# A change to a kernel

A Trainium2 kernel in Tile for eight cores. Each change is traced through the code before it is run; then its result is given, and at the end why.

## The inputs

From the reference program:

~~~python
kernel_name = 'mk_audio_tower_d1_tok_audfeat512_r4_d1231c'
~~~

The reference program's inputs, by name, type and shape, before any split over the cores:

~~~text
x: bfloat16 [32, 256, 128]
L0_tok_W: bfloat16 [640, 128]
L0_tok_b: bfloat16 [128]
L0_attn_w_qkv: bfloat16 [128, 384]
L0_attn_w_out: bfloat16 [128, 128]
L0_attn_b_out: bfloat16 [128]
L0_attn_gamma: bfloat16 [128]
L0_attn_beta: bfloat16 [128]
L0_ffn_Wr: bfloat16 [128, 8]
L0_ffn_br: bfloat16 [8]
L0_ffn_W1: bfloat16 [8, 128, 128]
L0_ffn_b1: bfloat16 [8, 128]
L0_ffn_W2: bfloat16 [8, 128, 128]
L0_ffn_b2: bfloat16 [8, 128]
~~~

## The kernel

This version passes the check below.

~~~python
import functools
import concourse.bass as bass
import concourse.tile as tile
from concourse import mybir
from concourse.libnrt import (
    PhysicalAddress,
    get_dma_mask_from_physical,
    logical_to_physical_core_id,
)
from concourse.masks import make_identity
BF = mybir.dt.bfloat16
F32 = mybir.dt.float32
ALU = mybir.AluOpType
ACTF = mybir.ActivationFunctionType
AX = mybir.AxisListType
EPS = 1e-5
NB = 4
E = 8
BIG = 1e30
def input_shard_spec():
    return {"x": (("core_a", "core_b", "hbm"), None, None)}
def route(arm):
    rank = arm.logical % 8
    src = logical_to_physical_core_id(arm.logical, arm.node_id_4, trn_type="TRN2")
    dst = logical_to_physical_core_id(arm.logical - rank, arm.node_id_4, trn_type="TRN2")
    mask = get_dma_mask_from_physical(src, dst)
    return rank, PhysicalAddress.from_phys(dst), mask
def total_from(node_id):
    t = 0
    d = logical_to_physical_core_id(0, node_id, trn_type="TRN2")
    for r in range(1, 8):
        s = logical_to_physical_core_id(r, node_id, trn_type="TRN2")
        t += bin(get_dma_mask_from_physical(s, d)).count("1")
    return t
def kernel(tc, ins, outs):
    ins = {k: v[tuple(slice(None) for _ in v.shape)] for k, v in ins.items()}
    nc = tc.nc
    out = outs[0][:, :, :]
    from contextlib import ExitStack
    with ExitStack() as es:
        cp = es.enter_context(tc.sbuf_pool(name="const", bufs=1))
        wp = es.enter_context(tc.sbuf_pool(name="work", bufs=2))
        ps_sc = es.enter_context(tc.psum_pool(name="psc", bufs=2))
        ps_mm = es.enter_context(tc.psum_pool(name="pmm", bufs=2))
        ps_pv = es.enter_context(tc.psum_pool(name="ppv", bufs=1))
        ps_y = es.enter_context(tc.psum_pool(name="py", bufs=1))
        def const(shape, dt, name):
            return cp.tile(shape, dt, name=name)
        nc.scalar.preload_act_table_set("natural_log_exp_and_others")
        xl = []
        for b in range(NB):
            t = const([128, 2, 128], BF, f"xl{b}")
            xl.append(t)
        xv = ins["x"].rearrange("b (p j) f -> b p j f", j=2)
        nc.sync.dma_start(out=xl[0][:], in_=xv[0])
        Wt = const([128, 5, 128], BF, "Wt")
        nc.scalar.dma_start(out=Wt[:], in_=ins["L0_tok_W"].rearrange("(k f) u -> f k u", f=128))
        BR = const([128, 2, 128], BF, "BR")
        nc.vector.memset(BR[:], 0.0)
        wq_raw = const([128, 384], BF, "wqraw")
        nc.sync.dma_start(out=wq_raw[:], in_=ins["L0_attn_w_qkv"][:, :])
        gb = const([128, 2], BF, "gb")
        nc.sync.dma_start(out=gb[:, 0:1], in_=ins["L0_attn_gamma"].unsqueeze(1))
        nc.sync.dma_start(out=gb[:, 1:2], in_=ins["L0_attn_beta"].unsqueeze(1))
        nc.sync.dma_start(out=BR[0:1, 0, :], in_=ins["L0_tok_b"].unsqueeze(0))
        nc.sync.dma_start(out=xl[1][:], in_=xv[1])
        wout = const([128, 128], BF, "wout")
        nc.sync.dma_start(out=wout[:], in_=ins["L0_attn_w_out"][:, :])
        bout = const([1, 128], BF, "bout")
        nc.sync.dma_start(out=bout[:], in_=ins["L0_attn_b_out"].unsqueeze(0))
        nc.sync.dma_start(out=xl[2][:], in_=xv[2])
        nc.sync.dma_start(out=xl[3][:], in_=xv[3])
        W1 = const([128, E, 128], BF, "W1")
        nc.sync.dma_start(out=W1[:], in_=ins["L0_ffn_W1"].rearrange("e h f -> h e f"))
        W2 = const([128, E, 128], BF, "W2")
        nc.sync.dma_start(out=W2[:], in_=ins["L0_ffn_W2"].rearrange("e f h -> f e h"))
        Wr = const([128, E], BF, "Wr")
        nc.sync.dma_start(out=Wr[:], in_=ins["L0_ffn_Wr"][:, :])
        brb = const([128, E], BF, "brb")
        nc.sync.dma_start(out=brb[:], in_=ins["L0_ffn_br"].partition_broadcast(128))
        b1r = const([E, E, 128], BF, "b1r")
        nc.sync.dma_start(
            out=b1r[:].rearrange("p e f -> p (e f)"),
            in_=ins["L0_ffn_b1"].rearrange("e f -> (e f)").partition_broadcast(E),
        )
        B2 = const([128, 128], BF, "B2")
        nc.gpsimd.memset(B2[:], 0.0)
        nc.sync.dma_start(out=B2[0:E, :], in_=ins["L0_ffn_b2"][:, :])
        ident = const([128, 128], BF, "ident")
        make_identity(nc, ident[:])
        E0 = const([128, 128], BF, "E0")
        nc.vector.memset(E0[:], 0.0)
        nc.vector.memset(E0[0:1, :], 1.0)
        epst = const([128, 2], F32, "epst")
        nc.vector.memset(epst[:, 0:1], EPS)
        nc.vector.memset(epst[:, 1:2], EPS * EPS)
        mask2 = const([128, 2], F32, "mask2")
        idf = const([128, 128], F32, "idf")
        nc.vector.tensor_copy(idf[:], ident[:])
        nc.vector.reduce_sum(
            out=mask2[:], in_=idf[:].rearrange("p (r s i) -> p s r i", r=4, s=2), axis=AX.XY
        )
        w8 = const([128, E], F32, "w8")
        for e in range(E):
            nc.gpsimd.memset(w8[:, e : e + 1], float(E - e))
        LB = const([128, E, 128], BF, "LB")
        nc.gpsimd.memset(LB[:], 0.0)
        nc.gpsimd.affine_select(
            out=LB[0:E, :, :], in_=b1r[:], pattern=[[-1, E], [0, 128]],
            compare_op=ALU.is_equal, fill=-BIG, base=0, channel_multiplier=1,
        )
        xT = []
        for b in range(NB):
            t = const([128, 2, 130], BF, f"xT{b}")
            nc.gpsimd.memset(t[:, :, 128:130], 0.0)
            xT.append(t)
        vaug = []
        for b in range(2):
            t = const([128, 2, 8, 17], BF, f"vaug{b}")
            nc.gpsimd.memset(t[:], 1.0)
            vaug.append(t)
        oh = []
        for g in range(2):
            t = const([128, 4, 128], BF, f"oh{g}")
            nc.gpsimd.memset(t[:], 0.0)
            oh.append(t)
        gf = const([128, 1], F32, "gf")
        nc.vector.tensor_copy(gf[:], gb[:, 0:1])
        Wg = const([128, 384], BF, "Wg")
        nc.vector.tensor_scalar(Wg[:], wq_raw[:], gf[:], None, ALU.mult)
        pb = ps_mm.tile([128, 4], F32, name="pb", tag="mm")
        nc.tensor.matmul(pb[:, 0:1], lhsT=wq_raw[:, 0:128], rhs=gb[:, 1:2], start=True, stop=True)
        nc.tensor.matmul(pb[:, 1:2], lhsT=wq_raw[:, 256:384], rhs=gb[:, 1:2], start=True, stop=True)
        bqm = const([128, 2], F32, "bqm")
        nc.vector.tensor_scalar(bqm[:], mask2[:], pb[:, 0:1], None, ALU.mult)
        bv = const([128, 1], BF, "bv")
        nc.vector.tensor_copy(bv[:], pb[:, 1:2])
        pbo = ps_mm.tile([1, 128], F32, name="pbo", tag="mm")
        nc.tensor.matmul(pbo[:], lhsT=bv[:], rhs=wout[:], start=True, stop=True)
        nc.vector.tensor_tensor(BR[0:1, 1, :], pbo[:], bout[:], ALU.add)
        hx = [const([128, 2, 128], F32, f"hx{b}") for b in range(NB)]
        h2 = [const([128, 2, 128], F32, f"h2{b}") for b in range(NB)]
        ot = [const([128, 2, 128], BF, f"ot{b}") for b in range(NB)]
        xnT = [const([128, 256], BF, f"xnT{b}") for b in range(NB)]
        x2T = [const([128, 4, 128], BF, f"x2T{g}") for g in range(2)]
        def front(b):
            tp = ps_mm.tile([128, 2, 128], BF, name="tp", tag="mm")
            for j in range(2):
                nc.tensor.transpose(tp[:, j, :], xl[b][:, j, :], ident[:])
            yield
            nc.vector.tensor_copy(xT[b][:, :, 0:128], tp[:])
            yield
            cv = ps_mm.tile([128, 2, 128], F32, name="cv", tag="mm")
            for j in range(2):
                for k in range(5):
                    par, off = (j + k) % 2, (j + k) // 2
                    nc.tensor.matmul(
                        cv[:, j, :], lhsT=xT[b][:, par, off : off + 128], rhs=Wt[:, k, :],
                        start=(k == 0), stop=False,
                    )
                nc.tensor.matmul(cv[:, j, :], lhsT=E0[:], rhs=BR[:, 0, :], start=False, stop=True)
            yield
            st = wp.tile([128, 2, 6], F32, name="st", tag="st")
            mv = wp.tile([128, 2, 2], F32, name="mv", tag="mv")
            for j in range(2):
                nc.vector.bn_stats(st[:, j, :], cv[:, j, :])
                nc.vector.bn_aggr(mv[:, j, :], st[:, j, :])
            yield
            lnv = wp.tile([128, 2, 2], F32, name="lnv", tag="lnv")
            nc.scalar.activation(lnv[:, 0, :], mv[:, :, 1], ACTF.Ln, bias=epst[:, 0:1])
            nc.scalar.activation(lnv[:, 1, :], mv[:, :, 1], ACTF.Ln, bias=epst[:, 1:2], scale=1.0 + EPS)
            rc = wp.tile([128, 2, 2], F32, name="rc", tag="rc")
            nc.scalar.activation(rc[:], lnv[:], ACTF.Exp, scale=-0.5)
            yield
            nm = wp.tile([128, 2], F32, name="nm", tag="nm")
            nc.vector.scalar_tensor_tensor(nm[:], mv[:, :, 0], -1.0, rc[:, 0, :], ALU.mult, ALU.mult)
            s1 = wp.tile([128, 2], F32, name="s1", tag="s1")
            nc.vector.tensor_scalar(s1[:], rc[:, 0, :], 1.0, None, ALU.add)
            xn = wp.tile([128, 2, 128], BF, name="xn", tag="xn")
            for j in range(2):
                nc.vector.tensor_scalar(
                    xn[:, j, :], cv[:, j, :], mv[:, j, 0:1], rc[:, 1, j : j + 1], ALU.subtract, ALU.mult
                )
                nc.scalar.activation(
                    hx[b][:, j, :], cv[:, j, :], ACTF.Identity, bias=nm[:, j : j + 1], scale=s1[:, j : j + 1]
                )
            yield
            tq = ps_mm.tile([128, 2, 128], BF, name="tq", tag="mm")
            for j in range(2):
                nc.tensor.transpose(tq[:, j, :], xn[:, j, :], ident[:])
            yield
            nc.vector.tensor_copy(xnT[b][:].rearrange("d (p j) -> d j p", j=2), tq[:])
        def attn(b):
            qk = ps_mm.tile([128, 2, 256], F32, name="qk", tag="mm")
            for i in range(2):
                nc.tensor.matmul(
                    qk[:, i, :], lhsT=Wg[:, 128 * i : 128 * i + 128], rhs=xnT[b][:], start=True, stop=True
                )
            yield
            qT = wp.tile([128, 2, 256], BF, name="qT", tag="qT")
            kT = wp.tile([128, 256], BF, name="kT", tag="kT")
            for par in range(2):
                nc.scalar.activation(
                    qT[:, par, :], qk[:, 0, :], ACTF.Identity,
                    bias=bqm[:, par : par + 1], scale=mask2[:, par : par + 1],
                )
            nc.vector.tensor_copy(kT[:], qk[:, 1, :])
            yield
            vp = ps_mm.tile([128, 2, 128], F32, name="vp", tag="mm")
            for s in range(2):
                nc.tensor.matmul(
                    vp[:, s, :], lhsT=xnT[b][:, 128 * s : 128 * s + 128], rhs=Wg[:, 256:384],
                    start=True, stop=True,
                )
            va = vaug[b % 2]
            nc.vector.tensor_copy(
                va[:, :, :, 0:16], vp[:].rearrange("p s (h i) -> p s h i", h=8)
            )
            yield
            PT = wp.tile([128, 8, 384], BF, name="PT", tag="PT")
            for r in range(4):
                yield
                sc = ps_sc.tile([128, 2, 512], F32, name="sc", tag="sc")
                rows = slice(32 * r, 32 * r + 32)
                for par in range(2):
                    nc.tensor.matmul(
                        sc[:, par, 0:256], lhsT=kT[rows, 0:128], rhs=qT[rows, par, :],
                        start=True, stop=True, tile_position=(32 * r, 0),
                    )
                    nc.tensor.matmul(
                        sc[:, par, 256:384], lhsT=kT[rows, 128:256], rhs=qT[rows, par, 128:256],
                        start=True, stop=True, tile_position=(32 * r, 0),
                    )
                nc.scalar.activation(PT[:, 2 * r : 2 * r + 2, :], sc[:, :, 0:384], ACTF.Exp, scale=0.25)
                for c0 in (0, 256):
                    nc.gpsimd.affine_select(
                        out=PT[:, 2 * r : 2 * r + 2, c0 : c0 + 128], in_=PT[:, 2 * r : 2 * r + 2, c0 : c0 + 128],
                        pattern=[[0, 2], [1, 128]], compare_op=ALU.is_ge, fill=0.0, base=0,
                        channel_multiplier=-1,
                    )
            yield
            O = ps_pv.tile([128, 2, 8, 17], F32, name="O", tag="pv")
            for h in range(8):
                nc.tensor.matmul(O[:, 0, h, :], lhsT=PT[:, h, 0:128], rhs=va[:, 0, h, :], start=True, stop=True)
                nc.tensor.matmul(O[:, 1, h, :], lhsT=PT[:, h, 128:256], rhs=va[:, 0, h, :], start=True, stop=False)
                nc.tensor.matmul(O[:, 1, h, :], lhsT=PT[:, h, 256:384], rhs=va[:, 1, h, :], start=False, stop=True)
            yield
            rl = wp.tile([128, 2, 8], F32, name="rl", tag="rl")
            nc.vector.reciprocal(rl[:], O[:, :, :, 16])
            On = wp.tile([128, 2, 8, 16], BF, name="On", tag="On")
            nc.vector.tensor_tensor(
                On[:], O[:, :, :, 0:16], rl[:].unsqueeze(3).to_broadcast([128, 2, 8, 16]), ALU.mult
            )
            yield
            to = ps_mm.tile([128, 2, 128], BF, name="to", tag="mm")
            for s in range(2):
                nc.tensor.transpose(to[:, s, :], On[:, s].rearrange("p h i -> p (h i)"), ident[:])
            yield
            OT = wp.tile([128, 256], BF, name="OT", tag="OT")
            nc.vector.tensor_copy(OT[:], to[:].rearrange("p s t -> p (s t)"))
            yield
            pj = ps_mm.tile([128, 2, 128], F32, name="pj", tag="mm")
            OTv = OT[:].rearrange("d (p j) -> d j p", j=2)
            for j in range(2):
                nc.tensor.matmul(pj[:, j, :], lhsT=OTv[:, j, :], rhs=wout[:], start=True, stop=False)
                nc.tensor.matmul(pj[:, j, :], lhsT=E0[:], rhs=BR[:, 1, :], start=False, stop=True)
            yield
            nc.vector.tensor_tensor(h2[b][:], pj[:], hx[b][:], ALU.add)
            st = wp.tile([128, 2, 6], F32, name="st2", tag="st2")
            mv = wp.tile([128, 2, 2], F32, name="mv2", tag="mv2")
            for j in range(2):
                nc.vector.bn_stats(st[:, j, :], h2[b][:, j, :])
                nc.vector.bn_aggr(mv[:, j, :], st[:, j, :])
            yield
            lnv = wp.tile([128, 2], F32, name="lnv2", tag="lnv2")
            nc.scalar.activation(lnv[:], mv[:, :, 1], ACTF.Ln, bias=epst[:, 0:1])
            rc = wp.tile([128, 2], F32, name="rc2", tag="rc2")
            nc.scalar.activation(rc[:], lnv[:], ACTF.Exp, scale=-0.5)
            yield
            x2 = wp.tile([128, 2, 128], BF, name="x2", tag="x2")
            for j in range(2):
                nc.vector.tensor_scalar(
                    x2[:, j, :], h2[b][:, j, :], mv[:, j, 0:1], rc[:, j : j + 1], ALU.subtract, ALU.mult
                )
            yield
            tx = ps_mm.tile([128, 2, 128], BF, name="tx", tag="mm")
            for j in range(2):
                nc.tensor.transpose(tx[:, j, :], x2[:, j, :], ident[:])
            yield
            nc.vector.tensor_copy(x2T[b // 2][:, 2 * (b % 2) : 2 * (b % 2) + 2, :], tx[:])
        def ffn(g):
            xt = x2T[g]
            lg = ps_mm.tile([128, 4, E], F32, name="lg", tag="mm")
            for i in range(4):
                nc.tensor.matmul(lg[:, i, :], lhsT=xt[:, i, :], rhs=Wr[:], start=True, stop=True)
            yield
            lb = wp.tile([128, 4, E], F32, name="lb", tag="lb")
            nc.vector.tensor_tensor(lb[:], lg[:], brb[:].unsqueeze(1).to_broadcast([128, 4, E]), ALU.add)
            mx = wp.tile([128, 4], F32, name="mx", tag="mx")
            nc.vector.reduce_max(out=mx[:], in_=lb[:], axis=AX.X)
            d = wp.tile([128, 4, E], F32, name="d", tag="d")
            nc.vector.tensor_tensor(d[:], lb[:], mx[:].unsqueeze(2).to_broadcast([128, 4, E]), ALU.subtract)
            yield
            ex = wp.tile([128, 4, E], F32, name="ex", tag="ex")
            nc.scalar.activation(ex[:], d[:], ACTF.Exp)
            yield
            sq = wp.tile([128, 4, E], F32, name="sq", tag="sq")
            nc.vector.scalar_tensor_tensor(
                sq[:], d[:], 0.0, w8[:].unsqueeze(1).to_broadcast([128, 4, E]), ALU.is_ge, ALU.mult
            )
            ms = wp.tile([128, 4], F32, name="ms", tag="ms")
            nc.vector.reduce_max(out=ms[:], in_=sq[:], axis=AX.X)
            nc.vector.tensor_tensor(
                oh[g][:, :, 0:E], sq[:], ms[:].unsqueeze(2).to_broadcast([128, 4, E]), ALU.is_equal
            )
            se = wp.tile([128, 4], F32, name="se", tag="se")
            nc.vector.reduce_sum(out=se[:], in_=ex[:], axis=AX.X)
            G = wp.tile([128, 4], F32, name="G", tag="G")
            nc.vector.reciprocal(G[:], se[:])
            yield
            tm = ps_mm.tile([128, 4, 128], BF, name="tm", tag="mm")
            for i in range(4):
                nc.tensor.transpose(tm[:, i, :], oh[g][:, i, :], ident[:])
            yield
            M = wp.tile([128, 4, 128], BF, name="M", tag="M")
            nc.vector.tensor_copy(M[:], tm[:])
            yield
            h1s = []
            for ep in range(4):
                yield
                hp = ps_sc.tile([128, 2, 512], F32, name="hp", tag="sc")
                for s in range(2):
                    e = 2 * ep + s
                    nc.tensor.matmul(hp[:, s, :], lhsT=W1[:, e, :], rhs=xt[:], start=True, stop=False)
                    nc.tensor.matmul(hp[:, s, :], lhsT=LB[:, e, :], rhs=M[:], start=False, stop=True)
                h1 = wp.tile([128, 2, 512], BF, name="h1", tag=f"h1{ep}")
                if ep % 2 == 0:
                    nc.scalar.activation(h1[:], hp[:], ACTF.Relu)
                else:
                    nc.vector.tensor_scalar(h1[:], hp[:], 0.0, None, ALU.max)
                h1s.append(h1)
            yield
            y = ps_y.tile([128, 4, 128], F32, name="y", tag="y")
            for i in range(4):
                nc.tensor.matmul(y[:, i, :], lhsT=M[:, i, :], rhs=B2[:], start=True, stop=False)
                for e in range(E):
                    nc.tensor.matmul(
                        y[:, i, :], lhsT=h1s[e // 2][:, e % 2, 128 * i : 128 * i + 128], rhs=W2[:, e, :],
                        start=False, stop=(e == E - 1),
                    )
            yield
            for i in range(4):
                b, j = 2 * g + i // 2, i % 2
                nc.vector.scalar_tensor_tensor(
                    ot[b][:, j, :], y[:, i, :], G[:, i : i + 1], h2[b][:, j, :], ALU.mult, ALU.add
                )
        def chain(*gens):
            for g_ in gens:
                yield from g_
                yield
        def batch(b):
            yield from front(b)
            yield
            yield from attn(b)
        OFF = [0, 7, 14, 21]
        FOFF = 2
        run = [(OFF[b], batch(b), b) for b in range(NB)]
        done = {}
        t = 0
        active = list(run)
        while active:
            for item in list(active):
                off, gen, key = item
                if t >= off:
                    try:
                        next(gen)
                    except StopIteration:
                        active.remove(item)
                        done[key] = t
                        for g in range(2):
                            if key in (2 * g, 2 * g + 1) and 2 * g in done and 2 * g + 1 in done:
                                active.append((t + 1, ffn(g), 10 + g))
            t += 1
        rv = [const([128, 7, 256], BF, f"rv{b}") for b in range(NB)]
        ov = out.rearrange("(r b) (p j) f -> b p r (j f)", b=NB, j=2)
        same = all(
            logical_to_physical_core_id(lg, 0, trn_type="TRN2") == logical_to_physical_core_id(lg, 1, trn_type="TRN2")
            for lg in range(128)
        )
        n = 128 if same else 512
        with tc.collective(
            replica_groups=[list(range(8))], shared_outs=[t[:] for t in rv], sems=NB
        ) as cc:
            for arm in tc.SwitchCoreId([mybir.EngineType.Pool, mybir.EngineType.SP], n=n):
                rank, pa, mask = route(arm)
                if rank != 0:
                    for b in range(NB):
                        cc.remote_dma(
                            rv[b][:, rank - 1, :], ot[b][:].rearrange("p j f -> p (j f)"),
                            remote_sem=cc.sems[b], pid=pa.pnc, routing_id=pa.rid, dma_engine_mask=mask,
                        )
                else:
                    cc.wait_entry_barrier(synchronizes=[t[:] for t in rv])
                    for b in range(NB):
                        nc.sync.dma_start(out=ov[b, :, 0, :], in_=ot[b][0:126].rearrange("p j f -> p (j f)"))
                    for b in range(NB):
                        cc.wait_inc(cc.sems[b], total_from(arm.node_id_4), acquire=[rv[b][:]])
                        nc.sync.dma_start(out=ov[b, :, 1:8, :], in_=rv[b][0:126])
~~~

## The check

Each version is built for the chip and then run in the instruction-level simulator with its race detector on. The run must end, and the outputs must be finite and agree with the reference within bounds. A version can fail by a data race, a semaphore race, a deadlock, NaN or inf, wrong values, a read of memory that it has not written, or a refusal by the build. The simulator fills memory that was never written with NaN and refuses most reads of bytes that still belong to an earlier tile. Tile gives a tile its slot at its first write; tiles of one tag take their slots in the order in which the code first writes them, while other ready work may be reordered; a deadlock over slots is found when the kernel is built. The race detector takes semaphore waits and drains, with what follows from them, as order. Queue order serves between TensorE's matmuls and transposes, except in the row-tile case below; on another engine it does not order a compute instruction's write after an earlier compute instruction's read, whatever the distance. It also counts as data races, when nothing orders them, two engines on one PSUM bank and 32-partition quadrant, reads included; two matmuls from different row tiles of one tiling mode into one bank and quadrant; and two Pool instructions in which different Q7 cores both read or both write the same 16 partitions, the cores being counted from each operand's start partition. A wait on an engine's compute instruction covers its earlier compute instructions. Most reads of SBUF or PSUM bytes last written under another tensor's name are refused, padding included.

## Change 1, to the kernel above

~~~diff
--- before.py
+++ after.py
@@ -41,103 +41,89 @@
         cp = es.enter_context(tc.sbuf_pool(name="const", bufs=1))
         wp = es.enter_context(tc.sbuf_pool(name="work", bufs=2))
         ps_sc = es.enter_context(tc.psum_pool(name="psc", bufs=2))
-        ps_mm = es.enter_context(tc.psum_pool(name="pmm", bufs=2))
+        ps_mm = es.enter_context(tc.psum_pool(name="pmm", bufs=3))
         ps_pv = es.enter_context(tc.psum_pool(name="ppv", bufs=1))
-        ps_y = es.enter_context(tc.psum_pool(name="py", bufs=1))
         def const(shape, dt, name):
             return cp.tile(shape, dt, name=name)
         nc.scalar.preload_act_table_set("natural_log_exp_and_others")
+        xv = ins["x"].rearrange("b (p j) f -> b p j f", j=2)
         xl = []
         for b in range(NB):
             t = const([128, 2, 128], BF, f"xl{b}")
             xl.append(t)
-        xv = ins["x"].rearrange("b (p j) f -> b p j f", j=2)
-        nc.sync.dma_start(out=xl[0][:], in_=xv[0])
-        Wt = const([128, 5, 128], BF, "Wt")
-        nc.scalar.dma_start(out=Wt[:], in_=ins["L0_tok_W"].rearrange("(k f) u -> f k u", f=128))
         BR = const([128, 2, 128], BF, "BR")
         nc.vector.memset(BR[:], 0.0)
-        wq_raw = const([128, 384], BF, "wqraw")
-        nc.sync.dma_start(out=wq_raw[:], in_=ins["L0_attn_w_qkv"][:, :])
+        E0 = const([128, 128], BF, "E0")
+        nc.vector.memset(E0[:], 0.0)
+        nc.vector.memset(E0[0:1, :], 1.0)
+        ident = const([128, 128], BF, "ident")
+        make_identity(nc, ident[:])
+        Wt = const([128, 5, 128], BF, "Wt")
+        wqkv = const([128, 384], BF, "wqkv")
         gb = const([128, 2], BF, "gb")
+        wout = const([128, 128], BF, "wout")
+        W1 = const([128, E, 128], BF, "W1")
+        W2 = const([128, E, 128], BF, "W2")
+        Wr = const([128, E], BF, "Wr")
+        brb = const([128, E], BF, "brb")
+        b1r = const([E, E, 128], BF, "b1r")
+        B2 = const([128, 128], BF, "B2")
+        nc.sync.dma_start(out=xl[0][:], in_=xv[0])
+        nc.scalar.dma_start(out=Wt[:], in_=ins["L0_tok_W"].rearrange("(k f) u -> f k u", f=128))
+        nc.sync.dma_start(out=BR[0:1, 0, :], in_=ins["L0_tok_b"].unsqueeze(0))
+        nc.sync.dma_start(out=xl[1][:], in_=xv[1])
         nc.sync.dma_start(out=gb[:, 0:1], in_=ins["L0_attn_gamma"].unsqueeze(1))
         nc.sync.dma_start(out=gb[:, 1:2], in_=ins["L0_attn_beta"].unsqueeze(1))
-        nc.sync.dma_start(out=BR[0:1, 0, :], in_=ins["L0_tok_b"].unsqueeze(0))
-        nc.sync.dma_start(out=xl[1][:], in_=xv[1])
-        wout = const([128, 128], BF, "wout")
+        nc.sync.dma_start(out=wqkv[:], in_=ins["L0_attn_w_qkv"][:, :])
+        nc.sync.dma_start(out=xl[2][:], in_=xv[2])
         nc.sync.dma_start(out=wout[:], in_=ins["L0_attn_w_out"][:, :])
-        bout = const([1, 128], BF, "bout")
-        nc.sync.dma_start(out=bout[:], in_=ins["L0_attn_b_out"].unsqueeze(0))
-        nc.sync.dma_start(out=xl[2][:], in_=xv[2])
         nc.sync.dma_start(out=xl[3][:], in_=xv[3])
-        W1 = const([128, E, 128], BF, "W1")
+        nc.sync.dma_start(out=BR[0:1, 1, :], in_=ins["L0_attn_b_out"].unsqueeze(0))
         nc.sync.dma_start(out=W1[:], in_=ins["L0_ffn_W1"].rearrange("e h f -> h e f"))
-        W2 = const([128, E, 128], BF, "W2")
-        nc.sync.dma_start(out=W2[:], in_=ins["L0_ffn_W2"].rearrange("e f h -> f e h"))
-        Wr = const([128, E], BF, "Wr")
         nc.sync.dma_start(out=Wr[:], in_=ins["L0_ffn_Wr"][:, :])
-        brb = const([128, E], BF, "brb")
         nc.sync.dma_start(out=brb[:], in_=ins["L0_ffn_br"].partition_broadcast(128))
-        b1r = const([E, E, 128], BF, "b1r")
         nc.sync.dma_start(
             out=b1r[:].rearrange("p e f -> p (e f)"),
             in_=ins["L0_ffn_b1"].rearrange("e f -> (e f)").partition_broadcast(E),
         )
-        B2 = const([128, 128], BF, "B2")
+        nc.sync.dma_start(out=W2[:], in_=ins["L0_ffn_W2"].rearrange("e f h -> f e h"))
         nc.gpsimd.memset(B2[:], 0.0)
         nc.sync.dma_start(out=B2[0:E, :], in_=ins["L0_ffn_b2"][:, :])
-        ident = const([128, 128], BF, "ident")
-        make_identity(nc, ident[:])
-        E0 = const([128, 128], BF, "E0")
-        nc.vector.memset(E0[:], 0.0)
-        nc.vector.memset(E0[0:1, :], 1.0)
         epst = const([128, 2], F32, "epst")
         nc.vector.memset(epst[:, 0:1], EPS)
         nc.vector.memset(epst[:, 1:2], EPS * EPS)
-        mask2 = const([128, 2], F32, "mask2")
-        idf = const([128, 128], F32, "idf")
-        nc.vector.tensor_copy(idf[:], ident[:])
-        nc.vector.reduce_sum(
-            out=mask2[:], in_=idf[:].rearrange("p (r s i) -> p s r i", r=4, s=2), axis=AX.XY
-        )
-        w8 = const([128, E], F32, "w8")
-        for e in range(E):
-            nc.gpsimd.memset(w8[:, e : e + 1], float(E - e))
-        LB = const([128, E, 128], BF, "LB")
-        nc.gpsimd.memset(LB[:], 0.0)
-        nc.gpsimd.affine_select(
-            out=LB[0:E, :, :], in_=b1r[:], pattern=[[-1, E], [0, 128]],
-            compare_op=ALU.is_equal, fill=-BIG, base=0, channel_multiplier=1,
-        )
         xT = []
         for b in range(NB):
             t = const([128, 2, 130], BF, f"xT{b}")
-            nc.gpsimd.memset(t[:, :, 128:130], 0.0)
+            nc.vector.memset(t[:, :, 128:130], 0.0)
             xT.append(t)
+        Wqp = const([128, 2, 4, 2, 16], BF, "Wqp")
+        nc.vector.memset(Wqp[:], 0.0)
         vaug = []
         for b in range(2):
             t = const([128, 2, 8, 17], BF, f"vaug{b}")
             nc.gpsimd.memset(t[:], 1.0)
             vaug.append(t)
-        oh = []
-        for g in range(2):
-            t = const([128, 4, 128], BF, f"oh{g}")
-            nc.gpsimd.memset(t[:], 0.0)
-            oh.append(t)
-        gf = const([128, 1], F32, "gf")
-        nc.vector.tensor_copy(gf[:], gb[:, 0:1])
-        Wg = const([128, 384], BF, "Wg")
-        nc.vector.tensor_scalar(Wg[:], wq_raw[:], gf[:], None, ALU.mult)
-        pb = ps_mm.tile([128, 4], F32, name="pb", tag="mm")
-        nc.tensor.matmul(pb[:, 0:1], lhsT=wq_raw[:, 0:128], rhs=gb[:, 1:2], start=True, stop=True)
-        nc.tensor.matmul(pb[:, 1:2], lhsT=wq_raw[:, 256:384], rhs=gb[:, 1:2], start=True, stop=True)
-        bqm = const([128, 2], F32, "bqm")
-        nc.vector.tensor_scalar(bqm[:], mask2[:], pb[:, 0:1], None, ALU.mult)
-        bv = const([128, 1], BF, "bv")
-        nc.vector.tensor_copy(bv[:], pb[:, 1:2])
-        pbo = ps_mm.tile([1, 128], F32, name="pbo", tag="mm")
-        nc.tensor.matmul(pbo[:], lhsT=bv[:], rhs=wout[:], start=True, stop=True)
-        nc.vector.tensor_tensor(BR[0:1, 1, :], pbo[:], bout[:], ALU.add)
+        gbf = const([128, 2], F32, "gbf")
+        w8 = const([128, E], F32, "w8")
+        LB = const([128, E, 128], BF, "LB")
+        oh = [const([128, 4, 128], BF, f"oh{g}") for g in range(2)]
+        def prep_attn():
+            nc.vector.tensor_copy(gbf[:], gb[:])
+            wq = wqkv[:, 0:128].rearrange("d (r s i) -> d r s i", r=4, s=2)
+            for par in range(2):
+                nc.gpsimd.tensor_copy(Wqp[:, par, :, par, :], wq[:, :, par, :])
+        def prep_ffn():
+            for e in range(E):
+                nc.gpsimd.memset(w8[:, e : e + 1], float(E - e))
+            for g in range(2):
+                nc.gpsimd.memset(oh[g][:], 0.0)
+            nc.gpsimd.memset(LB[:], 0.0)
+            nc.gpsimd.affine_select(
+                out=LB[0:E, :, :], in_=b1r[:], pattern=[[-1, E], [0, 128]],
+                compare_op=ALU.is_equal, fill=-BIG, base=0, channel_multiplier=1,
+            )
+        hs = [const([128, 2, 128], F32, f"hs{b}") for b in range(NB)]
         hx = [const([128, 2, 128], F32, f"hx{b}") for b in range(NB)]
         h2 = [const([128, 2, 128], F32, f"h2{b}") for b in range(NB)]
         ot = [const([128, 2, 128], BF, f"ot{b}") for b in range(NB)]
@@ -160,66 +146,68 @@
                     )
                 nc.tensor.matmul(cv[:, j, :], lhsT=E0[:], rhs=BR[:, 0, :], start=False, stop=True)
             yield
+            nc.scalar.activation(hs[b][:], cv[:], ACTF.Identity)
             st = wp.tile([128, 2, 6], F32, name="st", tag="st")
             mv = wp.tile([128, 2, 2], F32, name="mv", tag="mv")
             for j in range(2):
                 nc.vector.bn_stats(st[:, j, :], cv[:, j, :])
+            for j in range(2):
                 nc.vector.bn_aggr(mv[:, j, :], st[:, j, :])
             yield
             lnv = wp.tile([128, 2, 2], F32, name="lnv", tag="lnv")
             nc.scalar.activation(lnv[:, 0, :], mv[:, :, 1], ACTF.Ln, bias=epst[:, 0:1])
             nc.scalar.activation(lnv[:, 1, :], mv[:, :, 1], ACTF.Ln, bias=epst[:, 1:2], scale=1.0 + EPS)
+            yield
             rc = wp.tile([128, 2, 2], F32, name="rc", tag="rc")
             nc.scalar.activation(rc[:], lnv[:], ACTF.Exp, scale=-0.5)
             yield
+            xn = wp.tile([128, 2, 128], BF, name="xn", tag="xn")
+            for j in range(2):
+                nc.vector.tensor_scalar(
+                    xn[:, j, :], hs[b][:, j, :], mv[:, j, 0:1], rc[:, 1, j : j + 1], ALU.subtract, ALU.mult
+                )
+            yield
+            if b == 0:
+                prep_attn()
+            tq = ps_mm.tile([128, 2, 128], BF, name="tq", tag="mm")
+            for j in range(2):
+                nc.tensor.transpose(tq[:, j, :], xn[:, j, :], ident[:])
             nm = wp.tile([128, 2], F32, name="nm", tag="nm")
             nc.vector.scalar_tensor_tensor(nm[:], mv[:, :, 0], -1.0, rc[:, 0, :], ALU.mult, ALU.mult)
             s1 = wp.tile([128, 2], F32, name="s1", tag="s1")
             nc.vector.tensor_scalar(s1[:], rc[:, 0, :], 1.0, None, ALU.add)
-            xn = wp.tile([128, 2, 128], BF, name="xn", tag="xn")
-            for j in range(2):
-                nc.vector.tensor_scalar(
-                    xn[:, j, :], cv[:, j, :], mv[:, j, 0:1], rc[:, 1, j : j + 1], ALU.subtract, ALU.mult
-                )
-                nc.scalar.activation(
-                    hx[b][:, j, :], cv[:, j, :], ACTF.Identity, bias=nm[:, j : j + 1], scale=s1[:, j : j + 1]
-                )
-            yield
-            tq = ps_mm.tile([128, 2, 128], BF, name="tq", tag="mm")
-            for j in range(2):
-                nc.tensor.transpose(tq[:, j, :], xn[:, j, :], ident[:])
-            yield
-            nc.vector.tensor_copy(xnT[b][:].rearrange("d (p j) -> d j p", j=2), tq[:])
+            yield
+            nc.vector.tensor_scalar(
+                xnT[b][:].rearrange("d (p j) -> d j p", j=2), tq[:], gbf[:, 0:1], gbf[:, 1:2], ALU.mult, ALU.add
+            )
+            for j in range(2):
+                nc.gpsimd.tensor_scalar(
+                    hx[b][:, j, :], hs[b][:, j, :], s1[:, j : j + 1], nm[:, j : j + 1], ALU.mult, ALU.add
+                )
         def attn(b):
-            qk = ps_mm.tile([128, 2, 256], F32, name="qk", tag="mm")
-            for i in range(2):
-                nc.tensor.matmul(
-                    qk[:, i, :], lhsT=Wg[:, 128 * i : 128 * i + 128], rhs=xnT[b][:], start=True, stop=True
-                )
-            yield
             qT = wp.tile([128, 2, 256], BF, name="qT", tag="qT")
             kT = wp.tile([128, 256], BF, name="kT", tag="kT")
+            kp = ps_mm.tile([128, 256], F32, name="kp", tag="mm")
+            nc.tensor.matmul(kp[:], lhsT=wqkv[:, 128:256], rhs=xnT[b][:], start=True, stop=True)
+            yield
+            nc.scalar.activation(kT[:], kp[:], ACTF.Identity)
+            qp = ps_mm.tile([128, 2, 256], F32, name="qp", tag="mm")
             for par in range(2):
-                nc.scalar.activation(
-                    qT[:, par, :], qk[:, 0, :], ACTF.Identity,
-                    bias=bqm[:, par : par + 1], scale=mask2[:, par : par + 1],
-                )
-            nc.vector.tensor_copy(kT[:], qk[:, 1, :])
-            yield
+                nc.tensor.matmul(
+                    qp[:, par, :], lhsT=Wqp[:, par].rearrange("d r s i -> d (r s i)"), rhs=xnT[b][:],
+                    start=True, stop=True,
+                )
+            yield
+            nc.scalar.activation(qT[:], qp[:], ACTF.Identity)
             vp = ps_mm.tile([128, 2, 128], F32, name="vp", tag="mm")
             for s in range(2):
                 nc.tensor.matmul(
-                    vp[:, s, :], lhsT=xnT[b][:, 128 * s : 128 * s + 128], rhs=Wg[:, 256:384],
+                    vp[:, s, :], lhsT=xnT[b][:, 128 * s : 128 * s + 128], rhs=wqkv[:, 256:384],
                     start=True, stop=True,
                 )
             va = vaug[b % 2]
-            nc.vector.tensor_copy(
-                va[:, :, :, 0:16], vp[:].rearrange("p s (h i) -> p s h i", h=8)
-            )
-            yield
             PT = wp.tile([128, 8, 384], BF, name="PT", tag="PT")
-            for r in range(4):
-                yield
+            def scores(r):
                 sc = ps_sc.tile([128, 2, 512], F32, name="sc", tag="sc")
                 rows = slice(32 * r, 32 * r + 32)
                 for par in range(2):
@@ -231,13 +219,29 @@
                         sc[:, par, 256:384], lhsT=kT[rows, 128:256], rhs=qT[rows, par, 128:256],
                         start=True, stop=True, tile_position=(32 * r, 0),
                     )
-                nc.scalar.activation(PT[:, 2 * r : 2 * r + 2, :], sc[:, :, 0:384], ACTF.Exp, scale=0.25)
-                for c0 in (0, 256):
-                    nc.gpsimd.affine_select(
-                        out=PT[:, 2 * r : 2 * r + 2, c0 : c0 + 128], in_=PT[:, 2 * r : 2 * r + 2, c0 : c0 + 128],
-                        pattern=[[0, 2], [1, 128]], compare_op=ALU.is_ge, fill=0.0, base=0,
-                        channel_multiplier=-1,
-                    )
+                return sc
+            def probs(r, sc):
+                blk = PT[:, 2 * r : 2 * r + 2, :]
+                nc.scalar.activation(blk, sc[:, :, 0:384], ACTF.Exp, scale=0.25)
+                diag = blk.rearrange("p h (a c) -> p h a c", a=3)[:, :, 0:3:2, :]
+                nc.gpsimd.affine_select(
+                    out=diag, in_=diag, pattern=[[0, 2], [0, 2], [1, 128]],
+                    compare_op=ALU.is_ge, fill=0.0, base=0, channel_multiplier=-1,
+                )
+            yield
+            s0 = scores(0)
+            s1_ = scores(1)
+            nc.vector.tensor_copy(va[:, :, :, 0:16], vp[:].rearrange("p s (h i) -> p s h i", h=8))
+            yield
+            probs(0, s0)
+            yield
+            probs(1, s1_)
+            s0 = scores(2)
+            s1_ = scores(3)
+            yield
+            probs(2, s0)
+            yield
+            probs(3, s1_)
             yield
             O = ps_pv.tile([128, 2, 8, 17], F32, name="O", tag="pv")
             for h in range(8):
@@ -270,6 +274,7 @@
             mv = wp.tile([128, 2, 2], F32, name="mv2", tag="mv2")
             for j in range(2):
                 nc.vector.bn_stats(st[:, j, :], h2[b][:, j, :])
+            for j in range(2):
                 nc.vector.bn_aggr(mv[:, j, :], st[:, j, :])
             yield
             lnv = wp.tile([128, 2], F32, name="lnv2", tag="lnv2")
@@ -340,7 +345,7 @@
                     nc.vector.tensor_scalar(h1[:], hp[:], 0.0, None, ALU.max)
                 h1s.append(h1)
             yield
-            y = ps_y.tile([128, 4, 128], F32, name="y", tag="y")
+            y = ps_pv.tile([128, 4, 128], F32, name="y", tag="pv")
             for i in range(4):
                 nc.tensor.matmul(y[:, i, :], lhsT=M[:, i, :], rhs=B2[:], start=True, stop=False)
                 for e in range(E):
@@ -362,8 +367,7 @@
             yield from front(b)
             yield
             yield from attn(b)
-        OFF = [0, 7, 14, 21]
-        FOFF = 2
+        OFF = [0,4,8,12]
         run = [(OFF[b], batch(b), b) for b in range(NB)]
         done = {}
         t = 0
@@ -381,6 +385,8 @@
                             if key in (2 * g, 2 * g + 1) and 2 * g in done and 2 * g + 1 in done:
                                 active.append((t + 1, ffn(g), 10 + g))
             t += 1
+            if t == 16:
+                prep_ffn()
         rv = [const([128, 7, 256], BF, f"rv{b}") for b in range(NB)]
         ov = out.rearrange("(r b) (p j) f -> b p r (j f)", b=NB, j=2)
         same = all(
~~~

### Trace

1. Hunks in order.
- Pools: `pmm` goes from 2 to 3 buffers and `py` goes away.
- Setup: DMAs are reordered. `wqraw`, `bout`, `Wg`, `mask2`, `bqm`, `bv`, `pb` and `pbo` go. `wqkv`, `Wqp`, `gbf` and `hs` come. The `xT` pads are now cleared by VectorE.
- `prep_attn` and `prep_ffn` are called late.
- `front`: `cv` is copied to `hs`, `xn` reads `hs`, gamma and beta are applied at `xnT`, and `hx` is made on GpSimd.
- `attn`: `kp`, `qp` and `vp` replace `qk` and `vp`. Scores are issued in pairs, with one `affine_select` per pair of heads.
- `y` moves to tag `pv`. `OFF = [0,4,8,12]`. `prep_ffn()` runs at t == 16.

2. PSUM space. A `psc` slot is [128,2,512] F32, 4096 B or 2 banks; two slots make 4. In `pmm` the largest tile is `qp`, 2*256*4 = 2048 B, one bank; three slots make 3. `ppv` holds O (1088 B) and y (2048 B) in one bank. The sum is 4+3+1 = 8 banks, which fits exactly.

3. Are late-prepared tiles written before their readers in code? `prep_attn` runs in front(0) at relative step 7. `gbf` is first read at step 8 of batch 0, and `Wqp` at step 10; every other batch is later. `prep_ffn` runs between steps 15 and 16. A batch, counted by its yields, goes: tp 0, xT 1, cv 2, hs/mv 3, lnv 4, rc 5, xn 6, tq 7, xnT/hx 8, kp 9, kT/qp 10, qT/vp 11, scores 0-1 and va 12, probs 13 to 16 (scores 2-3 at 14), O 17, On 18, to 19, OT 20, pj 21, h2 22, lnv2 23, x2 24, tx 25, x2T 26. Batch 1 ends at t = 30, so ffn(0) starts at 31. `w8`, `oh` and `LB` are therefore emitted well before it.

4. `vaug[b % 2]` is shared by batches 0 and 2. Could batch 2's copy of `vp` be emitted before batch 0's O matmuls? Batch 0 reads it at t = 17. Batch 2 writes it at 8+12 = 20. For batches 1 and 3 the times are 21 and 24. Program order is right, and Tile's WAR tracking then makes the copy wait.

5. Slot cycles in `mm`. At t = 11 batch 0 reads `qp` and writes `vp`, batch 1 (relative 7) writes `tq`, and batch 2 (relative 3) still has to read `cv`: three live tiles, three slots. At t = 19 batch 0 writes `to`, batch 2 writes `vp`, batch 3 writes `tq`: three again, all read at t = 20. Batch 2's `vp` waits for O of batch 0, emitted at 17, which needs no later `mm` tile. At t = 33 batch 2 writes `tx` and batch 3 `pj`. No release depends on a later first write.

6. Slot cycles in `sc` with two slots. Batch 0 fills both at 12. `probs(0)` at 13 and `probs(1)` at 14 precede `scores(2)` and `scores(3)` at 14. `probs(3)` at 16 is emitted before batch 1's `scores(0)` at 16, since the active list visits batch 0 first. The `hp` tiles start at 31+7 = 38, after batch 3's last scores at 26. No tile is needed ahead of its predecessor's reader.

7. Slot cycles in `pv`, one slot: O at 17, 21, 25, 29, each read one step later; y of ffn(0) at 42, read at 43; y of ffn(1) at 50. These are disjoint. In `work`, two buffers with a lag of 4 allow a life of under 8 steps; mv lives 3 to 7, kT 10 to 14, qT 11 to 14, PT 13 to 17. All fit.

8. Row tiles into one bank: `scores(0)` and `scores(1)` use rows 0 and 32 but land in different tiles, hence different banks. `scores(2)` takes a slot only once its earlier tile is released, whose activation followed its matmuls. Both `par` matmuls of one r share the row tile. No unordered pair arises.

9. Two engines on the `cv` bank: ScalarE copies `cv` to `hs` while VectorE runs `bn_stats` on it. Both reads are of one Tile tensor, and Tile serialises same-bank pairs on two engines. The removed `xn` and `hx` reads of `cv` only shorten its life.

10. Does `Wqp` reproduce the masked q? `Wqp[:, par, :, par, :]` receives `wq[:, :, par, :]`, both [128,4,16], over a zero memset. Flattened, column r*32+s*16+i is nonzero only for s == par, which equals the old `mask2` scaling. Rows 32r..32r+31 of `kT` then meet head 2r+par only.

11. Biases. Formerly gamma scaled the weights, and beta entered through `bqm` and through `bv` into `BR` row 1. Now `xnT` = xn*gamma+beta feeds q, k and v directly, so the v bias arises itself and `BR[0:1,1,:]` needs just `b_out`, which its DMA writes after the memset. The k bias, once dropped as constant per query, is harmless in softmax. The results agree apart from rounding.

12. Causal mask. `diag` takes a = 0 and 2 of three blocks of 128, shape [128,2,2,128]. The pattern gives c - p >= 0 for both blocks: columns 0..127 and 256..383, the same two as the old loop. The middle block stays unmasked as before. It is partition plus three free dims, all in SBUF and starting at partition 0.

13. GpSimd operands: `hs`, `s1`, `nm`, `hx`, `Wqp` and `wqkv` all lie in SBUF. The Trainium skill bars GpSimd from PSUM, and no new Pool instruction names a PSUM tile. All start at partition 0, so each Q7 core keeps its own 16 partitions. `hx` = hs*(rc+1) - mean*rc, as before.

14. VectorE at `xnT`: one PSUM tensor `tq` plus two F32 pointer scalars from `gbf`. The Trainium skill asks both pointer scalars of an instruction to share a dtype, which they do, and allows one tensor input from PSUM. The output is bf16 in SBUF, so the 4-byte PSUM write rule does not arise.

15. Unwritten bytes: `xT` gets columns 0..127 by copy and 128..129 by memset. `sc[:, :, 0:384]` is covered by 0:256 and 256:384. `qp` and `kp` are fully written. `hs` is written whole before `xn` and `hx`. The send and receive code is untouched and still reads `ot`, written at t = 43 and 51 steps.

16. Weighing: no fault was met. The riskiest new access is the `vaug` rewrite under the tighter offsets, closed by `OFF = [0,4,8,12]` putting the write at 20 after the read at 17; next is the exact 8-bank fit, closed by moving `y` to tag `pv`. A small doubt remains over the builder's acceptance of the three-dim `affine_select`. The forecast is a pass.

Verdict before the run: it passes the check (chance of passing: 88 in 100).

### Result

The version passed the check.

## Why change 1 passed

A near version read memory that it had not written, or went out of bounds:

~~~text
concourse.bass_interp.WorkerFailure: Worker process crashed during simulation: 1 (exit code 1), 2 (exit code 1), 3 (exit code 1), 4 (exit code 1), 5 (exit code 1), 6 (exit code 1), 7 (exit code 1), 8 (exit code 1)
Worker 1 raised RuntimeError: Attempt to read data for sbuf tensor gbf_169 (id: 31) accessed memory that's uninitialized
(The other workers' errors are in this exception's `raised`, and on stderr.)
~~~

From that version to this one:

~~~diff
--- before.py
+++ after.py
@@ -168,4 +168,6 @@
                 )
             yield
+            if b == 0:
+                prep_attn()
             tq = ps_mm.tile([128, 2, 128], BF, name="tq", tag="mm")
             for j in range(2):
@@ -365,8 +367,6 @@
             yield from front(b)
             yield
-            if b == 0:
-                prep_attn()
             yield from attn(b)
-        OFF = [0, 7, 14, 21]
+        OFF = [0,4,8,12]
         run = [(OFF[b], batch(b), b) for b in range(NB)]
         done = {}
~~~

The place where it could most easily have broken is the first read of `gbf`. It is written by `nc.vector.tensor_copy(gbf[:], gb[:])` inside `prep_attn`. Its only readers are the `xnT` writes, with `gbf[:, 0:1], gbf[:, 1:2]`, at the end of `front`. Counted by yields in batch 0, the passing version calls `prep_attn()` at step 7, just before `tq`, and reads `gbf` at step 8. `Wqp` is written by the same call and first read by `qp` at step 10.

In the near version the call stood in `batch`, after `yield from front(b)` and a `yield`, at step 9. `front(0)` had then already issued the `xnT` instruction. The message, "sbuf tensor gbf_169 ... accessed memory that's uninitialized", names the tensor but no instruction; by the count of yields the only `gbf` read issued before its write is batch 0's `xnT`.

The deciding rule comes from the code and the check: a read depends only on writes issued before it, and most reads of unwritten memory are refused, the `xnT` instruction's read of `gbf` among them. No semaphore that Tile adds by itself could supply a write that comes later in the trace.

`OFF` also changed between the two versions. With the near version's [0, 7, 14, 21], batch 0 still read at 8 and wrote at 9, so the offsets neither cause nor cure this read. Moving the call alone was not run.

The trace in hindsight. The forecast was right. Step 3 decided it: it puts `prep_attn` at step 7 of batch 0 and the first `gbf` read at step 8, and a recount of the yields gives the same. Step 16 names the `vaug` rewrite as riskiest, whereas the near version broke on `gbf`, already closed in step 3. The pass settles the doubt over the three-dim `affine_select` for this build and simulator, and the exact 8-bank fit with the slot cycles of steps 5 to 7. It settles nothing about the chip.

To carry over. When setup moves into a helper called from interleaved generators, count the yields and confirm that the call is issued before the first reader of every tile it writes, including readers in an earlier stage than the one the helper is named for.
